# A change to a kernel

A Trainium2 kernel in raw Bass. Each change is traced through the code before it is run; then its result is given, and at the end why.

## The inputs

From the reference program:

~~~python
kernel_name = 'mk_perceiver_d1_seqx_r4_6a655e'
~~~

The reference program's inputs, by name, type and shape:

~~~text
x: float32 [32, 64, 256]
ctx_1024: float32 [32, 1601, 256]
L0_attn_Wr: float32 [256, 256]
L0_attn_Wk: float32 [256, 256]
L0_attn_Wv: float32 [256, 256]
L0_attn_Ww: float32 [256, 256]
L0_attn_Wo: float32 [256, 256]
L0_ffn_gate_w: float32 [8, 256]
L0_ffn_w1: float32 [8, 704, 256]
L0_ffn_w2: float32 [8, 256, 704]
L0_ffn_w3: float32 [8, 704, 256]
L0_ffn_sw1: float32 [704, 256]
L0_ffn_sw2: float32 [256, 704]
L0_ffn_sw3: float32 [704, 256]
~~~

## The kernel

This version passes the check below. Parts that the changes do not touch are left out, as marked.

~~~python
from contextlib import ExitStack
import numpy as np
import concourse.bass as bass
from concourse import mybir
F32 = mybir.dt.float32
F16 = mybir.dt.float16
I32 = mybir.dt.int32
U32 = mybir.dt.uint32
ALU = mybir.AluOpType
ACT = mybir.ActivationFunctionType
AX = mybir.AxisListType
P = 128
B, T, D = 32, 64, 256
N = 1601
KC = D // P
TILES = B * T // P
SEGS = 8
L = -(-N // SEGS)
GB = P // SEGS
GROUPS = B // GB
STEPS = T + SEGS - 1
SLOTS = STEPS + 1
W = L + 1
BIG = 1e30
QC = 2 * L
QUARTERS = SEGS // 2
HC = 2 * QC
UNITS = QUARTERS * TILES
GUNITS = UNITS // GROUPS
GTILES = TILES // GROUPS
LOADS = 2 * TILES
CT = -(-N // P)
CTH = -(-CT // 2)
ROWS_RING = 5
HD = 16
CH = 512
CHUNKS = B * T // CH
CTILES = CH // P
E, HID = 8, 704
HH = HID // 2
HC3 = -(-HH // P)
FULL = HH // P
CB = 4
CODES = -(-STEPS // CB)
MOE_TILES = 2 * TILES + E - 1
EPS_LN = 1e-5
EPS_RMS = float(np.finfo(np.float32).eps)
BELOW = 1.0 - 2.0 ** -24
MID = N + 1
NONE = -16384.0
LW = L + 1
DISTS = 4
HALF_RSQRT_MAGIC = float(0x5F3759DF - 0x00800000)
QB = 32 // SEGS
LEFT = [lane + 1 if lane % SEGS < SEGS - 1 else lane - SEGS + 1 for lane in range(32)]
RIGHT = [lane - 1 if lane % SEGS else lane + SEGS - 1 for lane in range(32)]
FIRST_LANE = [lane // SEGS * SEGS + SEGS - 1 for lane in range(32)]
SPAN = SEGS * L
FAR_ROW = QB * SPAN
LANE_STEP = FAR_ROW - L
FAR_BASE = 31 * LANE_STEP + SPAN
FAR_SIZE = 103 * FAR_ROW
LN_INCS = 2 * CTILES + 1 + 6 + CTILES
STEP_INCS = 2 + 3 * (STEPS - 1)
GATE_OWN = 6 + 2 * CTILES + 1 + 2 + 3
LATENTS_AT = {6: 1, 13: 2, 20: 3}
SHAPED = 13
BACK_INCS = 1 + 3 * STEPS + (STEPS - T)
def bc(ap, n, at):
    ap = ap.unsqueeze(at)
    return ap.to_broadcast([n if k == at else s for k, s in enumerate(ap.shape)])
class Tally:
    def __init__(self):
        self.n = 0
    def __call__(self, by=1):
        self.n += by
        return self.n
def interleave(main, other, each):
    for n, _ in enumerate(main):
        for _ in range(each(n)):
            next(other, None)
    run(other)
def beside(main, other, each):
    for n, _ in enumerate(main):
        for _ in range(each(n)):
            next(other, None)
        yield
    yield from other
def together(*parts):
    parts = list(parts)
    while parts:
        for part in list(parts):
            try:
                next(part)
            except StopIteration:
                parts.remove(part)
        yield
def run(steps):
    for _ in steps:
        pass
def chain(*parts):
    for part in parts:
        yield from part
def unit_rows(u):
    return min(N, (u % QUARTERS + 1) * QC) - u % QUARTERS * QC
def pair_of(pair):
    return 2 * pair, 2 * pair + 1
def ctx_slot(n):
    return n % 4 if n < LOADS // GROUPS else n % 2
def ctx_value(n):
    half = LOADS // GROUPS
    use = n // 4 if n < half else half // 4 + (n - half) // 2
    return 32 * (use + 1)
def code_width(q):
    return min(CB, STEPS - q * CB)
def scan_value(g, step):
    return g * STEP_INCS + 2 + 3 * step
def code_value(g, q, done):
    return 5 * g * CODES + max(5 * q - 1, 0) + done
def codes_end(g, q):
    return 5 * g * CODES + min(5 * q + 9, 5 * CODES)
def dist_slot_value(u):
    return 32 * (u // DISTS + 1)
def rows_value(n):
    return sum(16 if m // 2 % 2 == 0 else 32 for m in range(n % ROWS_RING, n + 1, ROWS_RING))
def behind_second(n):
    if n < 6:
        return 0
    if n < 33:
        return min((n - 6) % 4, 1)
    if n < STEPS:
        return 1
    if n < STEPS + 21:
        return min((n - STEPS) % 3, 1)
    return 1 if n % 4 == 0 else 0
def shared_beside(n):
    return 1 if n % 5 in (1, 3) else 0
def half_chunks(n):
    return range(n % 2 * CTH, min(CT, (n % 2 + 1) * CTH))
def next_half(n):
    return [n + 2] if (n + 2) // (2 * GTILES) == n // (2 * GTILES) else []
def first_halves(pair):
    return [2 * pair, 2 * pair + 1] if pair % GTILES == 0 else []
def rec_order(others):
    yield from others
RUNS = [[("shared", t) for t in range(0, 4)], [("shared", t) for t in range(4, 8)],
        [("shared", t) for t in range(8, 12)], [("routed", t) for t in range(MOE_TILES)], [("shared", t) for t in range(12, 16)]]
FIRST = [sum(len(r) for r in RUNS[:n]) for n in range(len(RUNS))]
UNIT_OF = {unit: FIRST[n] + j for n, r in enumerate(RUNS) for j, unit in enumerate(r)}
def build(nc, x, ctx_nat, ctx_tr, wr_t, wk, wv_t, ww_t, wo_t, gate_t, w1_t, w3_t, w2_t, out):
    stack = ExitStack()
    with stack:
        sem = lambda name: stack.enter_context(nc.semaphore(name))
        psum = [stack.enter_context(nc.psum_tensor(f"bank{i}", [P, 512], F32)) for i in range(8)]
        latents2 = nc.dram_tensor("latents2", (B * T, D), F32).ap()
        kept_terms = nc.dram_tensor("kept_terms", (P, CT * P), F16).ap()
        spaced = nc.dram_tensor("spaced", (GB // QB * FAR_SIZE,), F32).ap()
        sorted_out = nc.dram_tensor("sorted_out", (MOE_TILES * P, D), F32).ap()
        cursor = [nc.sbuf_base + (-nc.sbuf_base) % 32]
        def place(name, free, dt=F32):
            size = int(np.prod(free)) * mybir.dt.size(dt)
            at = cursor[0]
            cursor[0] += size + (-size) % 32
            assert cursor[0] <= nc.sbuf_usable_end, (name, cursor[0], nc.sbuf_usable_end)
            return nc.alloc_sbuf_tensor_at(name, [P] + list(free), dt, offset=at)
        def zone(size):
            at = cursor[0]
            cursor[0] += size + (-size) % 32
            return at
        ident = place("ident", [P])
        ones = place("ones", [P])
        before = place("before", [P])
        blocks = place("blocks", [P])
        row2 = place("row2", [LW], F16)
        lane_i = place("lane_i", [1], I32)
        seg_i = place("seg_i", [1], I32)
# ... lines 177 to 183 left out
        lane_b, pick, own = place("lane_b", [1], I32), place("pick", [SEGS]), place("own", [GB], F16)
# ... lines 185 to 192 left out
        after = cursor[0]
# ... lines 194 to 206 left out
        TABLE = SLOTS * W * 4
        PATH = ROWS_RING * CTH * D * 4 + 3 * CTH * P * 4 + GB * T * 2 + CT * P * 2
        HALF_TILES = 2 * (2 * HH + HC3 * P) * 4
        table_at = [zone(max(TABLE, PATH + HALF_TILES)), zone(TABLE)]
        work_at = cursor[0]
        W_UP, W_DN = 2 * KC * HID * 4, 2 * HC3 * D * 4
        end_at = nc.sbuf_usable_end // 32 * 32
        kept_at = end_at - (W_UP + W_DN + 2 * KC * CH * 4)
        def at(offset):
            cursor[0] = offset
        at(lat_at)
        latT = place("latT", [KC, B * T])
        table, code = [], []
        for g in range(GROUPS):
            at(table_at[g])
            table.append(place(f"table{g}", [SLOTS, W]))
            at(table_at[g])
            code.append(place(f"code{g}", [SLOTS, 2 * W], F16))
        at(table_at[1])
        lat, latn = place("lat", [TILES, D]), [place(f"latn{i}", [CTILES, D]) for i in range(2)]
        more_ctxT = [place(f"ctxT{i}", [2, KC, HC]) for i in (2, 3)]
        assert cursor[0] <= table_at[1] + TABLE
        far = place("far", [SPAN])
        assert cursor[0] <= table_at[1] + TABLE
        at(table_at[1])
        made_terms = place("made_terms", [CT * P], F16)
        made_low, made_high = place("made_low", [CT * P]), place("made_high", [CT * P], F16)
        assert cursor[0] <= table_at[1] + TILES * D * 4
        at(work_at)
        col_min, least = place("col_min", [L]), place("least", [CB, LW])
        passes = [place(f"passes{i}", [CB, LW], F16) for i in range(2)]
        steps = [place(f"steps{i}", [CB, LW], F16) for i in range(2)]
        align_end = work_at + 6 * CB * L * 4 - 2624
        assert cursor[0] <= align_end
        ctxT = [place(f"ctxT{i}", [2, KC, HC]) for i in range(2)] + more_ctxT
        sq = [place(f"sq{i}", [2, KC, QC]) for i in range(2)]
        z = [place(f"z{i}", [QC]) for i in range(2)]
        root = [place(f"root{i}", [QC]) for i in range(2)]
        root2 = [place(f"root2{i}", [QC]) for i in range(2)]
        slope = [place(f"slope{i}", [QC]) for i in range(2)]
        dist = [place(f"dist{i}", [QC]) for i in range(DISTS)]
        at(table_at[0])
        rows_c = [place(f"rows_c{i}", [CTH, D]) for i in range(ROWS_RING)]
        on_path = [place(f"on_path{i}", [CTH, P]) for i in range(3)]
        path_terms, row_terms = place("path_terms", [GB, T], F16), place("row_terms", [CT * P], F16)
        assert cursor[0] <= table_at[0] + PATH
        at(table_at[0] + PATH)
        act_s = [place(f"act_s{i}", [HH]) for i in range(2)]
        hid = [place(f"hid{i}", [HH]) for i in range(2)]
        hidT = [place(f"hidT{i}", [HC3, P]) for i in range(2)]
# ... lines 257 to 297 left out
        built, set_up = sem("built"), sem("set_up")
# ... lines 299 to 302 left out
        cleared, squared, ctx_read, product = sem("cleared"), sem("squared"), sem("ctx_read"), sem("product")
        z_dve, z_act, rooted, refined = sem("z_dve"), sem("z_act"), sem("rooted"), sem("refined")
        slope_dve, slope_act, dist_done = sem("slope_dve"), sem("slope_act"), sem("dist_done")
        dist_out = [sem(f"dist_out{i}") for i in range(DISTS)]
        filled, padded, table_in = sem("filled"), sem("padded"), sem("table_in")
        step_done, coded, barred, back_done, termed, spread = (
            sem(n) for n in ("step_done", "coded", "barred", "back_done", "termed", "spread"))
        numbered, shaped, terms_kept, terms_in = sem("numbered"), sem("shaped"), sem("terms_kept"), sem("terms_in")
# ... lines 311 to 327 left out
        src_crossed, src_turned = sem("src_crossed"), sem("src_turned")
        upped, silued, hid_done, hid_crossed, hidT_act, hidT_dve, downed, y_done = (
            sem(n) for n in ("upped", "silued", "hid_done", "hid_crossed", "hidT_act", "hidT_dve", "downed", "y_done"))
        y_out = [sem(f"y_out{i}") for i in range(2)]
        back_in = [sem(f"back_in{t}") for t in range(TILES)]
        shared_added, result = sem("shared_added"), sem("result")
        BUILT = 18
        SET_UP = 12
        TABLE_IN = 16 * GTILES
        PADDED = 16 * 2 * GB
        x_tiles = x.rearrange("b t d -> (b t) d").rearrange("(n p) d -> p n d", p=P)
        out_tiles = out.rearrange("b t d -> (b t) d").rearrange("(n p) d -> p n d", p=P)
        counts, totals = psum[5][:, 0:TILES * E], psum[5][:, TILES * E:2 * TILES * E]
        places = psum[5][:, 2 * TILES * E:2 * TILES * E + MOE_TILES]
        def path_bank(n, part):
            return psum[2 + n % 2 * 4 + part]
        def shared_x(t, k):
            return h2T[t // CTILES % 2][:, k, t % CTILES * P:(t % CTILES + 1) * P]
        def gpsimd_program(e):
# ... lines 347 to 351 left out
            e.affine_select(out=ident[:, :], in_=ident[:, :], compare_op=ALU.not_equal, fill=1.0, base=0,
                            pattern=[[-1, P]], channel_multiplier=1).then_inc(built, 1)
            e.iota(lane_i[:, :], [[0, 1]], base=0, channel_multiplier=1).then_inc(built, 1)
            iota(row1[:, :], [[1, L]], 1, 0).then_inc(built, 1)
            iota(inject[:, :], [[1, STEPS]], 0, 0).then_inc(built, 1)
            iota(expert_io[:, :], [[1, GB]], 0, 0).then_inc(built, 1)
            e.memset(blocks[:, :], 1.0).then_inc(built, 1)
            e.wait_ge(built, 7)
# ... lines 360 to 367 left out
                            pattern=[[1, P]], channel_multiplier=-1).then_inc(built, 1)
            e.memset(ones[:, :], 1.0).then_inc(built, 1)
            e.memset(tiny[:, :], 1e-30).then_inc(built, 1)
            e.memset(magic[:, :], HALF_RSQRT_MAGIC).then_inc(built, 1)
            for i in range(2):
                e.memset(passes[i][:, :, L:LW], 0.0).then_inc(built, 1)
                e.memset(steps[i][:, :, L:LW], 0.0).then_inc(built, 1)
            def clear_table(g):
                tb = table[g]
                e.memset(tb[:, 0:2, :], BIG).then_inc(cleared, 1)
            e.memset(far[:, :], BIG).then_inc(filled, 1)
            e.memset(dist[QUARTERS - 1][:, N - (QUARTERS - 1) * QC:QC], BIG).then_inc(filled, 1)
            clear_table(0)
            e.wait_ge(bb_done, TILES)
            iota(made_low[:, :], [[2, CT * P]], 2 - MID, 0).then_inc(numbered, 1)
            e.wait_ge(lat_turned, 2 * CHUNKS)
            e.wait_ge(bb_done, TILES)
            e.wait_ge(product, GUNITS)
            e.wait_ge(dist_done, GUNITS)
            e.wait_ge(terms_kept, 16)
            e.wait_ge(padded, PADDED)
            clear_table(1)
            e.wait_ge(gate_own, GATE_OWN * CHUNKS)
# ... lines 391 to 394 left out
            def load_source(k):
                e.indirect_dma_start(
                    out=src[k % 3][:, :], out_offset=None, in_=latents2[:, :],
                    in_offset=bass.IndirectOffsetOnAxis(ap=order[:, k:k + 1], axis=0)).then_inc(src_in[k % 3], 16)
            e.wait_ge(order_known, 3)
            e.wait_ge(latents2_out, 16 * CHUNKS)
# ... lines 401 to 407 left out
            e.wait_ge(downed, 2 * UNIT_OF["routed", MOE_TILES - 1] + 2)
            for t in range(TILES):
                for k in range(2):
                    e.indirect_dma_start(
                        out=back[:, t, k, :], out_offset=None, in_=sorted_out[:, :],
                        in_offset=bass.IndirectOffsetOnAxis(ap=slot_i[:, t, k:k + 1], axis=0)).then_inc(back_in[t], 16)
        def vector_program(e):
            ln_n, gate_n, slot_n = Tally(), Tally(), Tally()
            e.wait_ge(built, BUILT)
            e.tensor_scalar(seg_i[:, :], lane_i[:, :], SEGS - 1, SEGS - 1, ALU.bitwise_and,
                            ALU.bitwise_xor).then_inc(set_up, 1)
            e.wait_ge(set_up, 1)
            e.tensor_copy(seg[:, :], seg_i[:, :]).then_inc(set_up, 1)
            e.wait_ge(set_up, 2)
            e.tensor_scalar(start[:, :], seg[:, :], 0.0, BIG, ALU.is_gt, ALU.mult).then_inc(set_up, 1)
            e.tensor_scalar(shift_rows[:, :], seg[:, :], float(L), -0.5 * MID, ALU.mult, ALU.add).then_inc(set_up, 1)
            e.tensor_scalar(inject[:, :], inject[:, :], seg[:, 0:1], None, ALU.subtract).then_inc(set_up, 1)
            e.tensor_scalar(last[:, :], seg[:, :], float(SEGS - 1), -20000.0, ALU.is_ge, ALU.mult).then_inc(set_up, 1)
            e.wait_ge(set_up, 6)
            e.tensor_scalar(row2[:, 0:L], row1[:, :], shift_rows[:, 0:1], 2.0, ALU.add, ALU.mult).then_inc(set_up, 1)
            e.tensor_scalar(inject[:, :], inject[:, :], float(T), 60000.0 + 2 * N - MID, ALU.is_ge, ALU.mult).then_inc(set_up, 1)
            e.wait_ge(set_up, 8)
            e.tensor_scalar(inject[:, :], inject[:, :], -60000.0, None, ALU.add).then_inc(set_up, 1)
            e.memset(row2[:, L:LW], 0.0).then_inc(set_up, 1)
            for i in range(2):
                e.tensor_scalar(passes[i][:, :, L:LW], passes[i][:, :, L:LW], last[:, 0:1], None, ALU.add).then_inc(set_up, 1)
            e.wait_ge(set_up, SET_UP)
            def layer_norm(n, from_, to):
                for t in range(CTILES):
# ... lines 437 to 468 left out
            def latents(c):
                e.wait_ge(lat_in[c], 16)
                if c >= 2:
                    e.wait_ge(lat_turned, 2 * (c - 1))
                yield from layer_norm(c, lat[:, c * CTILES:(c + 1) * CTILES, :], latn[c % 2])
                yield
            def distance_bias(u):
                pair, i, nq = u // QUARTERS, u % 2, unit_rows(u)
                e.wait_ge(product, u + 1)
                if u >= 2:
                    e.wait_ge(dist_done, u - 1)
                e.tensor_scalar(z[i][:, 0:nq], psum[u % 3][:, 0:nq], bb[:, pair:pair + 1], 0.0, ALU.add,
                                ALU.max).then_inc(z_dve, 1)
            def distance_refine(u):
                i, nq = u % 2, unit_rows(u)
                zi, sl = z[i][:, 0:nq], slope[i][:, 0:nq]
                e.wait_ge(rooted, 2 * (u + 1))
                e.tensor_tensor(zi, zi, root2[i][:, 0:nq], ALU.subtract).then_inc(refined, 1)
                if u < GUNITS:
                    e.tensor_scalar(sl.bitcast(I32), root2[i][:, 0:nq].bitcast(I32), -0.5, HALF_RSQRT_MAGIC, ALU.mult,
                                    ALU.add).then_inc(slope_dve, 1)
                    e.wait_ge(slope_dve, u + 1)
                else:
                    e.wait_ge(slope_act, u + 1 - GUNITS)
                e.wait_ge(refined, 2 * u + 1)
                e.tensor_tensor(zi, zi, sl, ALU.mult).then_inc(refined, 1)
            def distance_add(u):
                i, nq, slot = u % 2, unit_rows(u), u % DISTS
                e.wait_ge(refined, 2 * (u + 1))
                if u >= DISTS:
                    e.wait_ge(dist_out[slot], dist_slot_value(u - DISTS))
                elif slot == QUARTERS - 1:
                    e.wait_ge(filled, 2)
                e.tensor_tensor(dist[slot][:, 0:nq], root[i][:, 0:nq], z[i][:, 0:nq], ALU.add).then_inc(dist_done, 1)
            def distances(g):
                for u in range(g * GUNITS, (g + 1) * GUNITS):
                    if g == 0:
                        distance_bias(u)
                    if u > g * GUNITS:
                        distance_refine(u - 1)
                        distance_add(u - 1)
                    yield
                distance_refine(u)
                distance_add(u)
            def code_least(g, q):
                tb, k0, n = table[g], q * CB, code_width(q)
                e.scalar_tensor_tensor(least[:, 0:n, 0:L], tb[:, k0:k0 + n, 0:L], BELOW, tb[:, k0:k0 + n, 1:W], ALU.mult,
                                       ALU.min).then_inc(coded, 1)
            def code_passes(g, q):
                tb, k0, n, i = table[g], q * CB, code_width(q), q % 2
                e.wait_ge(coded, code_value(g, q, 1))
                e.tensor_tensor(passes[i][:, 0:n, 0:L], least[:, 0:n, 0:L], tb[:, k0 + 1:k0 + n + 1, 0:L],
                                ALU.is_ge).then_inc(coded, 1)
            def code_steps(g, q):
                tb, k0, n, i = table[g], q * CB, code_width(q), q % 2
                e.tensor_tensor(steps[i][:, 0:n, 0:L], least[:, 0:n, 0:L], tb[:, k0:k0 + n, 1:W],
                                ALU.is_lt).then_inc(coded, 1)
            def code_rows(g, q):
                n, i = code_width(q), q % 2
                e.wait_ge(coded, code_value(g, q, 3))
                e.tensor_tensor(steps[i][:, 0:n, :], bc(row2[:, :], n, 1), steps[i][:, 0:n, :],
                                ALU.subtract).then_inc(coded, 1)
            def code_final(g, q):
                k0, n, i = q * CB, code_width(q), q % 2
                e.wait_ge(coded, code_value(g, q, 4))
                e.wait_ge(barred, g * CODES + q + 1)
                e.tensor_tensor(code[g][:, k0:k0 + n, 0:LW], steps[i][:, 0:n, :], passes[i][:, 0:n, :],
                                ALU.add).then_inc(coded, 1)
# ... lines 537 to 550 left out
            def align(g):
                tb = table[g]
                e.wait_ge(table_in, TABLE_IN * (g + 1))
                for step in range(STEPS):
                    prev, cur = tb[:, step, :], tb[:, step + 1, :]
                    if step:
                        e.wait_ge(step_done, scan_value(g, step - 1))
                        e.stream_shuffle(cur[:, 0:1], prev[:, L:W], LEFT).then_inc(step_done, 1)
                    e.tensor_tensor(col_min[:, :], prev[:, 1:W], prev[:, 0:L], ALU.min).then_inc(step_done, 1)
                    code_piece(g, step)
                    first = start[:, 0:1] if step == 0 else cur[:, 0:1]
                    e.wait_ge(step_done, scan_value(g, step) - 1)
                    e.tensor_tensor_scan(cur[:, 1:W], col_min[:, :], cur[:, 1:W], first, ALU.min, ALU.add).then_inc(step_done, 1)
                    yield
                e.wait_ge(step_done, scan_value(g, STEPS - 1))
                for at in range(STEPS % CB, CB):
                    code_piece(g, STEPS // CB * CB + at)
# ... lines 568 to 573 left out
                done(g * BACK_INCS)
                e.memset(th[:, STEPS:SLOTS], float(2 * N - MID)).then_inc(back_done, 1)
                done()
                for step in range(STEPS - 1, -1, -1):
                    old, new = th[:, step + 1:step + 2], th[:, step:step + 1]
                    e.wait_ge(back_done, done.n)
                    e.stream_shuffle(beyond[:, L:LW], old, RIGHT).then_inc(back_done, 1)
                    e.tensor_scalar(beyond[:, 0:L], row2[:, 0:L], old, NONE, ALU.is_gt, ALU.mult).then_inc(back_done, 1)
                    if step == STEPS - 1:
# ... lines 583 to 588 left out
                        e.wait_ge(back_done, done.n)
                        e.tensor_tensor(new, new, inject[:, step:step + 1], ALU.max).then_inc(back_done, 1)
                        done()
                    yield
                assert done.n == BACK_INCS * (g + 1)
                e.wait_ge(back_done, done.n)
                path_features(g)
            def row_features():
                n = Tally()
                e.tensor_scalar(lane_b[:, :], lane_i[:, :], SEGS.bit_length() - 1, QB - 1, ALU.logical_shift_right,
                                ALU.bitwise_xor).then_inc(shaped, 1)
                e.tensor_scalar(pick[:, :], expert_io[:, 0:SEGS], seg[:, 0:1], None, ALU.is_equal).then_inc(shaped, 1)
                e.wait_ge(shaped, n(2))
                yield
                e.tensor_copy(own_b[:, :], lane_b[:, :]).then_inc(shaped, 1)
                e.tensor_tensor(pick_x[:, :], pick[:, 0:1], pick[:, 1:2], ALU.add).then_inc(shaped, 1)
                e.scalar_tensor_tensor(pick_k[:, :], pick[:, 2:3], 64.0, pick[:, 3:4], ALU.mult, ALU.add).then_inc(shaped, 1)
                e.scalar_tensor_tensor(pick_c[:, :], pick[:, 4:5], -64.0, pick[:, 5:6], ALU.mult, ALU.subtract).then_inc(shaped, 1)
                e.wait_ge(shaped, n(4))
                e.tensor_scalar(own[:, :], expert_io[:, :], own_b[:, 0:1], None, ALU.is_equal).then_inc(shaped, 1)
                n()
                yield
                e.wait_ge(numbered, 1)
                e.tensor_scalar(made_terms[:, :], made_low[:, :], pick_x[:, 0:1], pick_k[:, 0:1], ALU.mult,
                                ALU.add).then_inc(shaped, 1)
                yield
                e.tensor_tensor(made_low[:, :], made_low[:, :], made_low[:, :], ALU.mult).then_inc(shaped, 1)
                e.wait_ge(shaped, n(2))
                yield
                e.tensor_scalar(made_high[:, :], made_low[:, :], 1.0 / 64, None, ALU.mult).then_inc(shaped, 1)
                e.wait_ge(shaped, n())
                yield
                e.scalar_tensor_tensor(made_low[:, :], made_high[:, :], -64.0, made_low[:, :], ALU.mult,
                                       ALU.add).then_inc(shaped, 1)
                yield
                e.scalar_tensor_tensor(made_terms[:, :], made_high[:, :], pick[:, 4:5], made_terms[:, :], ALU.mult,
                                       ALU.add).then_inc(shaped, 1)
                e.wait_ge(shaped, n(2))
                yield
                e.scalar_tensor_tensor(made_terms[:, :], made_low[:, :], pick[:, 5:6], made_terms[:, :], ALU.mult,
                                       ALU.add).then_inc(shaped, 1)
                assert n() == SHAPED
                yield
            def path_features(g):
                n = Tally()
                n(9 * g)
                lim, lohi, low, sums = (beyond[:, 0:T + 1], beyond[:, T + 1:2 * T + 1], beyond[:, 2 * T + 1:3 * T + 1],
                                        passed[:, 0:T])
                e.stream_shuffle(lim, threshold[g][:, 0:T + 1], FIRST_LANE).then_inc(termed, 1)
                e.wait_ge(termed, n())
                e.tensor_scalar(lim, lim, float(-MID), None, ALU.max).then_inc(termed, 1)
                e.wait_ge(termed, n())
                e.tensor_tensor(lohi, beyond[:, 0:T], beyond[:, 1:T + 1], ALU.mult).then_inc(termed, 1)
                e.tensor_scalar(sums, beyond[:, 0:T], pick[:, 0:1], pick_c[:, 0:1], ALU.mult, ALU.add).then_inc(termed, 1)
                e.wait_ge(termed, n(2))
                e.tensor_scalar(high[:, :], lohi, 1.0 / 64, None, ALU.mult).then_inc(termed, 1)
                e.scalar_tensor_tensor(sums, beyond[:, 1:T + 1], pick[:, 1:2], sums, ALU.mult, ALU.add).then_inc(termed, 1)
                e.wait_ge(termed, n(2))
                e.scalar_tensor_tensor(low, high[:, :], -64.0, lohi, ALU.mult, ALU.add).then_inc(termed, 1)
                e.scalar_tensor_tensor(sums, high[:, :], pick[:, 2:3], sums, ALU.mult, ALU.subtract).then_inc(termed, 1)
                e.wait_ge(termed, n(2))
                e.scalar_tensor_tensor(feature[:, :], low, pick[:, 3:4], sums, ALU.mult, ALU.add).then_inc(termed, 1)
                e.wait_ge(termed, n())
                if g:
                    e.wait_ge(weighed, 2 * GTILES * g)
                e.tensor_tensor(path_terms[:, :, :], bc(feature[:, :], GB, 1), bc(own[:, :], T, 2), ALU.mult).then_inc(spread, 1)
            def add_rows(pairs):
                for pair in pairs:
                    for _ in range(4):
                        yield
                    e.wait_ge(rows_read, 2 * (pair + 1))
                    if pair == 0:
                        e.wait_ge(x_in, 16)
                    e.tensor_tensor(xr[:, pair, :], xr[:, pair, :], psum[pair % 2][:, 0:D], ALU.add).then_inc(added, 1)
                    yield
            def recurrence(c):
# ... lines 665 to 669 left out
                else:
                    e.wait_ge(product, UNITS)
                    e.wait_ge(dist_done, UNITS)
                yield from layer_norm(CHUNKS + 2 * c, xr[:, t0:t0 + CTILES, :], hn)
                yield
# ... lines 675 to 749 left out
            def gate_hidden(h):
                i = h % 2
                e.wait_ge(upped, 2 * h + 2)
                e.wait_ge(silued, h + 1)
                if h >= 2:
                    e.wait_ge(hid_crossed, h - 1)
                e.tensor_tensor(hid[i][:, :], psum[2 * i + 1][:, 0:HH], act_s[i][:, :], ALU.mult).then_inc(hid_done, 1)
            def turn_hidden(h):
                i, r = h % 2, HH - FULL * P
                e.wait_ge(hidT_act, h + 1)
                if h >= 2:
                    e.wait_ge(downed, h - 1)
                e.tensor_copy(hidT[i][0:r, FULL, :], psum[6][0:r, FULL * P:(FULL + 1) * P]).then_inc(hidT_dve, 1)
            def take_output(kind, t):
                n = UNIT_OF[kind, t]
                e.wait_ge(downed, 2 * n + 2)
                if kind == "shared":
                    e.tensor_tensor(xr[:, t, :], xr[:, t, :], psum[7][:, 0:D], ALU.add).then_inc(y_done, 1)
                else:
                    if t == 0:
                        e.wait_ge(placed, 2 * CHUNKS)
                    if t >= 2:
                        e.wait_ge(y_out[t % 2], 16 * (t // 2))
                    e.tensor_copy(y_sb[t % 2][:, :], psum[7][:, 0:D]).then_inc(y_done, 1)
# ... lines 774 to 786 left out
            def first_hidden(units):
                if units[0] == ("shared", 0):
                    e.wait_ge(rows_read, 2 * 8)
# ... lines 790 to 851 left out
            def slots():
# ... lines 853 to 868 left out
                e.wait_ge(slots_own, slot_n())
                e.tensor_single_scalar(tiles_i[:, :], tiles_i[:, :], 7, ALU.logical_shift_right).then_inc(slots_own, 1)
                e.wait_ge(slots_own, slot_n())
                e.tensor_copy(tiles_f[:, :], tiles_i[:, :]).then_inc(slots_own, 1)
# ... lines 873 to 898 left out
                e.tensor_single_scalar(tile_of_i[:, :, :], slot_i[:, :, :].bitcast(I32), 7,
                                       ALU.logical_shift_right).then_inc(slots_own, 1)
                e.tensor_single_scalar(place_of_i[:, :, :], slot_i[:, :, :].bitcast(I32), P - 1,
                                       ALU.bitwise_and).then_inc(slots_own, 1)
                e.wait_ge(slots_own, slot_n(2))
                e.tensor_copy(tile_of[:, :, :], tile_of_i[:, :, :]).then_inc(slots_own, 1)
# ... lines 905 to 947 left out
        def scalar_program(e):
# ... lines 949 to 965 left out
            def squares(u):
                n, q = divmod(u, 2)
                nq, i = unit_rows(u), u % 2
                e.wait_ge(ctx_in[ctx_slot(n)], ctx_value(n))
                if u >= 2:
                    e.wait_ge(product, u - 1)
                e.activation(sq[i][:, :, :, 0:nq], ctxT[ctx_slot(n)][:, :, :, q * QC:q * QC + nq],
                             ACT.Square).then_inc(squared, 1)
            def distance_roots(u):
# ... lines 975 to 978 left out
                else:
                    e.wait_ge(product, u + 1)
                    e.wait_ge(dist_done, u - 1)
                    e.activation(zi, psum[u % 3][:, 0:nq], ACT.Relu, bias=bb[:, pair:pair + 1]).then_inc(z_act, 1)
                    e.wait_ge(z_act, u - GUNITS + 1)
# ... lines 984 to 990 left out
            def distances(g):
                squares(g * GUNITS)
                for u in range(g * GUNITS, (g + 1) * GUNITS):
                    if u + 1 < (g + 1) * GUNITS:
                        squares(u + 1)
                    distance_roots(u)
                    yield
            def code_bar(g, q):
                n, i = code_width(q), q % 2
                e.wait_ge(coded, code_value(g, q, 2))
                e.activation(passes[i][:, 0:n, 0:L], passes[i][:, 0:n, 0:L], ACT.Copy, scale=NONE).then_inc(barred, 1)
            def align(g):
                for step in range(STEPS):
                    if step % CB == 2 and step > CB:
                        code_bar(g, step // CB - 1)
                    yield
                code_bar(g, CODES - 1)
                for step in range(STEPS):
                    yield
            def path_mask(n):
                m, left = on_path[n % 3], (len(half_chunks(n)) - 4) * P
                e.wait_ge(weighed, n + 1)
                if n >= 3:
                    e.wait_ge(rows_read, n - 2)
                e.activation(m[:, 0:4, :], path_bank(n, 0)[:, :].rearrange("p (c t) -> p c t", t=P), ACT.Relu).then_inc(folded, 1)
                e.activation(m[:, 4:4 + left // P, :], path_bank(n, 1)[:, 0:left].rearrange("p (c t) -> p c t", t=P),
                             ACT.Relu).then_inc(folded, 1)
                e.wait_ge(folded, 2 * n + 2)
                e.activation(m[:, 0:4 + left // P, :], m[:, 0:4 + left // P, :], ACT.Relu, bias=ones[:, 0:1],
                             scale=-1.0).then_inc(masked, 1)
            def add_rows(pairs):
                for pair in pairs:
                    for n in first_halves(pair):
                        path_mask(n)
                    yield
                    for half in range(2):
                        for n in next_half(2 * pair + half):
                            path_mask(n)
                        yield
                    yield
                    yield
            def key_weights():
                for k in range(KC):
                    e.wait_ge(ks_found, k + 1)
                    e.activation(w_ks[:, k, :], psum[4 + k][:, 0:D], ACT.Copy).then_inc(ks_done, 1)
            def norm_root(n):
                for _ in range(2):
                    yield
                e.wait_ge(ln, LN_INCS * n + 2 * CTILES + 1)
                e.activation(ln_a[:, :], ln_b[:, :], ACT.Sqrt).then_inc(ln_root, 1)
                for _ in range(4):
                    yield
# ... lines 1043 to 1084 left out
            def turn_source(t):
                e.wait_ge(src_crossed, t + 1)
                if t >= 2:
                    e.wait_ge(upped, 4 * UNIT_OF["routed", t - 2] + 4)
                e.activation(srcT[t % 2][:, :, :], psum[5][:, 0:D].rearrange("p (k n) -> p k n", k=KC),
                             ACT.Copy).then_inc(src_turned, 1)
            def silu_hidden(h):
                i = h % 2
                e.wait_ge(upped, 2 * h + 1)
                if h >= 2:
                    e.wait_ge(hid_done, h - 1)
                e.activation(act_s[i][:, :], psum[2 * i][:, 0:HH], ACT.Silu).then_inc(silued, 1)
            def turn_hidden(h):
                i = h % 2
                e.wait_ge(hid_crossed, h + 1)
                if h >= 2:
                    e.wait_ge(downed, h - 1)
                e.activation(hidT[i][:, 0:FULL, :], psum[6][:, 0:FULL * P].rearrange("p (c n) -> p c n", c=FULL),
                             ACT.Copy).then_inc(hidT_act, 1)
# ... lines 1104 to 1130 left out
                def gate(oc):
                    n = n0 + oc
                    e.wait_ge(projected, 4 * n + 1)
                    e.wait_ge(mixed, n)
                    e.activation(gate_r[:, :], psum[4][:, :], ACT.Sigmoid).then_inc(gated, 1)
                def rest(oc):
                    n = n0 + oc
                    e.wait_ge(projected, 4 * n + 2)
                    e.wait_ge(scanned, n)
                    e.activation(decay[:, :], psum[5][:, :], ACT.Sigmoid).then_inc(decayed, 1)
                    e.wait_ge(projected, 4 * n + 3)
                    e.activation(val[:, oc, :], psum[6][:, :], ACT.Copy).then_inc(valued, 1)
                def square(oc):
                    e.wait_ge(mixed, n0 + oc + 1)
                    e.activation(mix2[:, oc, :], mix[:, oc, :], ACT.Square).then_inc(mixed2, 1)
# ... lines 1146 to 1184 left out
        def tensor_program(e):
            def latents(c):
                e.wait_ge(ln, LN_INCS * (c + 1))
                for h in range(2):
                    if c:
                        e.wait_ge(lat_turned, 2 * c + h - 1)
                    for k in range(KC):
                        for j in range(2):
                            last = e.transpose(psum[6 + h][:, (2 * k + j) * P:(2 * k + j + 1) * P],
                                               latn[c % 2][:, 2 * h + j, k * P:(k + 1) * P], ident[:, :])
                    last.then_inc(lat_crossed, 1)
# ... lines 1196 to 1215 left out
            def path_weigh(n):
                pair = n // 2
                e.wait_ge(spread, pair // GTILES + 1)
                if n == 0:
                    e.wait_ge(terms_in, 16)
# ... lines 1221 to 1259 left out
            def key_weights():
                e.wait_ge(rec_in, 16 * 6)
                for k in range(KC):
                    for oc in range(KC):
                        last = e.matmul(psum[4 + k][:, oc * P:(oc + 1) * P], w_k[:, oc, k * P:(k + 1) * P], blocks[:, :],
                                        start=True, stop=True)
                    last.then_inc(ks_found, 1)
            def project(w, oc, bank):
                for k in range(KC):
                    last = e.matmul(psum[bank][:, :], w[:, k, oc * P:(oc + 1) * P], hT[:, k, :], start=(k == 0),
                                    stop=(k == KC - 1))
                last.then_inc(projected, 1)
# ... lines 1272 to 1349 left out
            def prepare(t):
                e.wait_ge(src_in[t % 3], 16 * (t // 3 + 1))
                if t:
                    e.wait_ge(src_turned, t)
                else:
                    e.wait_ge(order_known, 3)
                for k in range(KC):
                    last = e.transpose(psum[5][:, k * P:(k + 1) * P], src[t % 3][:, k * P:(k + 1) * P], ident[:, :])
                last.then_inc(src_crossed, 1)
                return e.value_load(tile_expert[0:1, t:t + 1], min_val=0, max_val=E - 1)
            def up(h, kind, t, half, ex):
                i = h % 2
                if kind == "shared":
                    e.wait_ge(h2_turned, 2 * (t // CTILES) + 2)
                    if h == 0:
                        e.wait_ge(shared_in, 16 * 6)
                        e.wait_ge(added, 8)
                        e.wait_ge(folded, 4 * GTILES)
                elif half == 0:
                    e.wait_ge(src_turned, t + 1)
# ... lines 1370 to 1387 left out
            def turn(h):
                i = h % 2
                e.wait_ge(hid_done, h + 1)
                if h:
                    e.wait_ge(hidT_act, h)
                    e.wait_ge(hidT_dve, h)
                for c in range(HC3):
                    r = min(P, HH - c * P)
                    last = e.transpose(psum[6][0:r, c * P:(c + 1) * P], hid[i][:, c * P:c * P + r], ident[:, :])
                last.then_inc(hid_crossed, 1)
# ... lines 1398 to 1445 left out
            def last_recurrence():
                c, t0, n0 = CHUNKS - 1, TILES - CTILES, KC * (CHUNKS - 1)
                first = [2 * UNIT_OF["shared", t] for t in range(8, 12)]
                def rise(unit):
                    for half in range(2):
                        up(first[unit] + half, "shared", 8 + unit, half, None)
                def cross(unit):
                    for half in range(2):
                        turn(first[unit] + half)
                def fall(unit):
                    for half in range(2):
                        down(first[unit] + half, "shared", 8 + unit, half, None)
# ... lines 1458 to 1470 left out
                for oc in range(KC):
# ... lines 1472 to 1481 left out
                    else:
                        e.wait_ge(hidT_act, first[0] + 2)
                        e.wait_ge(hidT_dve, first[0] + 2)
                    project(w_v, oc, 6)
                    e.wait_ge(kv_done, n) if oc else e.wait_ge(y_done, 8)
                    project(w_ks, oc, 7)
                e.wait_ge(gated, n0 + KC)
# ... lines 1489 to 1553 left out
        def sync_program(e):
            def load_ctxT(n):
                i, pair, half = ctx_slot(n), n // 2, n % 2
                c0, c1 = half * HC, min(N, (half + 1) * HC)
                for b in range(2):
                    e.dma_start(ctxT[i][:, b, :, 0:c1 - c0],
                                ctx_tr[pair_of(pair)[b]].rearrange("(k p) i -> p k i", p=P)[:, :, c0:c1]).then_inc(ctx_in[i], 16)
            def following(n):
                later = [m for m in range(n + 1, LOADS) if ctx_slot(m) == ctx_slot(n)]
                return later[:1]
# ... lines 1564 to 1577 left out
            def load_up(tile_, n, signal):
                for m, source in enumerate((w1_t, w3_t)):
                    e.dma_start(tile_[:, m, :, :], source[n].rearrange("(k p) n -> p k n", p=P)).then_inc(signal, 16)
            def load_dn(tile_, n, signal):
                for half in range(2):
                    r0 = half * HH
                    e.dma_start(tile_[:, half * HC3:half * HC3 + FULL, :],
                                w2_t[n, r0:r0 + FULL * P, :].rearrange("(k p) n -> p k n", p=P)).then_inc(signal, 16)
                    e.dma_start(tile_[0:HH - FULL * P, half * HC3 + FULL, :],
                                w2_t[n, r0 + FULL * P:r0 + HH, :]).then_inc(signal, 16)
            def store_latents2(c):
                t0 = c * CTILES
                e.wait_ge(ln, LN_INCS * (CHUNKS + 2 * c + 2))
                e.dma_start(latents2.rearrange("(n p) d -> p n d", p=P)[:, t0:t0 + CTILES, :],
                            hn[:, :, :]).then_inc(latents2_out, 16)
            def in_quadrant(b):
                return b % GB // QB * FAR_SIZE + FAR_BASE + b % QB * (SPAN - SEGS * FAR_ROW)
            def pad_distance(b):
                for row in (1 - SEGS, T):
                    e.dma_start(bass.AP(spaced.tensor, in_quadrant(b) + row * FAR_ROW, [[FAR_ROW, SEGS - 1], [1, SPAN]]),
                                far[0:SEGS - 1, :]).then_inc(padded, 16)
            def store_distance(u):
                pair, q = divmod(u, QUARTERS)
                i = u % DISTS
                e.wait_ge(dist_done, u + 1)
                if u == GUNITS:
                    e.wait_ge(table_in, TABLE_IN)
                for b in range(2):
                    e.dma_start(bass.AP(spaced.tensor, in_quadrant(pair_of(pair)[b]) + q * QC, [[FAR_ROW, T], [1, QC]]),
                                dist[i][b * T:(b + 1) * T, :]).then_inc(dist_out[i], 16)
            def load_table(pair):
                g, first = pair // GTILES, 2 * pair % GB
                lane = 32 - SEGS * (first % QB + 2)
                part = first // QB * 32 + lane
                e.wait_ge(padded, PADDED)
                e.wait_ge(cleared, g + 1)
                for i in range(DISTS):
                    e.wait_ge(dist_out[i], dist_slot_value(QUARTERS * pair + i))
                e.dma_start(table[g][part:part + 2 * SEGS, 1:1 + STEPS, 1:1 + L],
                            bass.AP(spaced.tensor, first // QB * FAR_SIZE + SPAN + lane * LANE_STEP,
                                    [[LANE_STEP, 2 * SEGS], [FAR_ROW, STEPS], [1, L]])).then_inc(table_in, 16)
            for c in range(CHUNKS):
                e.dma_start(lat[:, c * CTILES:(c + 1) * CTILES, :],
                            x_tiles[:, c * CTILES:(c + 1) * CTILES, :]).then_inc(lat_in[c], 16)
            for n in range(4):
                load_ctxT(n)
            e.wait_ge(filled, 1)
            for b in range(GB):
                pad_distance(b)
            for u in range(UNITS):
                if u % 2:
                    for m in following(u // 2):
                        e.wait_ge(ctx_read, u + 1)
                        e.wait_ge(squared, u + 1)
                        load_ctxT(m)
                if u % GUNITS:
                    store_distance(u - 1)
                    if u % QUARTERS == 1 and u % GUNITS > QUARTERS:
# ... lines 1636 to 1639 left out
                if u == GUNITS - 1:
                    e.wait_ge(shaped, SHAPED)
                    e.dma_start(kept_terms[:, :], made_terms[:, :]).then_inc(terms_kept, 16)
            e.wait_ge(product, UNITS)
# ... lines 1644 to 1647 left out
            for n in range(ROWS_RING):
                load_rows(n)
            e.wait_ge(dist_done, UNITS)
            for i in range(DISTS):
                e.wait_ge(dist_out[i], dist_slot_value(UNITS - DISTS + i))
            for tile_, source in ((w_k, wk), (w_r, wr_t), (w_v, wv_t), (w_w, ww_t), (w_o, wo_t), (w_g, gate_t)):
                e.dma_start(tile_[:, :, :], source.rearrange("(k p) n -> p k n", p=P)).then_inc(rec_in, 16)
            def add_rows(pairs):
                for pair in pairs:
                    yield
                    for half in range(2):
                        for b in range(2):
                            load_rows(4 * pair + 2 * half + b + ROWS_RING)
                        yield
                    yield
                    yield
            def recurrence(c):
                for _ in range(6 + 2 + 3 * KC + 2 + 6):
                    yield
                store_latents2(c)
                yield
# ... lines 1669 to 1699 left out
def kernel(x, ctx_1024, L0_attn_Wr, L0_attn_Wk, L0_attn_Wv, L0_attn_Ww, L0_attn_Wo, L0_ffn_gate_w,
# ... lines 1701 to 1711 left out
    aps = [nc.dram_tensor(n, a.shape, mybir.dt.from_np(a.dtype), kind="ExternalInput").ap() for n, a in arrays.items()]
    result = nc.dram_tensor("out_dram", (B, T, D), F32, kind="ExternalOutput").ap()
# ... lines 1714 to 1716 left out
~~~

## The check

Each version is built for the chip and then run in the instruction-level simulator with its race detector on. The run must end, and the outputs must be finite and agree with the reference within bounds. A version can fail by a data race, a semaphore race, a deadlock, NaN or inf, wrong values, a read of memory that it has not written, or a refusal by the build. The simulator fills memory that was never written with NaN and refuses most reads of bytes that still belong to an earlier tile.

## Change 1, to the kernel above

~~~diff
--- before.py
+++ after.py
@@ -51,15 +51,11 @@
 LW = L + 1
 DISTS = 4
 HALF_RSQRT_MAGIC = float(0x5F3759DF - 0x00800000)
-QB = 32 // SEGS
-LEFT = [lane + 1 if lane % SEGS < SEGS - 1 else lane - SEGS + 1 for lane in range(32)]
-RIGHT = [lane - 1 if lane % SEGS else lane + SEGS - 1 for lane in range(32)]
-FIRST_LANE = [lane // SEGS * SEGS + SEGS - 1 for lane in range(32)]
-SPAN = SEGS * L
-FAR_ROW = QB * SPAN
-LANE_STEP = FAR_ROW - L
-FAR_BASE = 31 * LANE_STEP + SPAN
-FAR_SIZE = 103 * FAR_ROW
+LEFT = [lane - 1 if lane % SEGS else lane + SEGS - 1 for lane in range(32)]
+RIGHT = [lane + 1 if lane % SEGS < SEGS - 1 else lane - SEGS + 1 for lane in range(32)]
+FIRST_LANE = [lane // SEGS * SEGS for lane in range(32)]
+LANE = STEPS * W
+PAD = (SEGS - 1) * W
 LN_INCS = 2 * CTILES + 1 + 6 + CTILES
 STEP_INCS = 2 + 3 * (STEPS - 1)
 GATE_OWN = 6 + 2 * CTILES + 1 + 2 + 3
@@ -154,7 +150,7 @@
         psum = [stack.enter_context(nc.psum_tensor(f"bank{i}", [P, 512], F32)) for i in range(8)]
         latents2 = nc.dram_tensor("latents2", (B * T, D), F32).ap()
         kept_terms = nc.dram_tensor("kept_terms", (P, CT * P), F16).ap()
-        spaced = nc.dram_tensor("spaced", (GB // QB * FAR_SIZE,), F32).ap()
+        spaced = nc.dram_tensor("spaced", (P, LANE), F32).ap()
         sorted_out = nc.dram_tensor("sorted_out", (MOE_TILES * P, D), F32).ap()
         cursor = [nc.sbuf_base + (-nc.sbuf_base) % 32]
         def place(name, free, dt=F32):
@@ -226,7 +222,7 @@
         lat, latn = place("lat", [TILES, D]), [place(f"latn{i}", [CTILES, D]) for i in range(2)]
         more_ctxT = [place(f"ctxT{i}", [2, KC, HC]) for i in (2, 3)]
         assert cursor[0] <= table_at[1] + TABLE
-        far = place("far", [SPAN])
+        far = place("far", [PAD])
         assert cursor[0] <= table_at[1] + TABLE
         at(table_at[1])
         made_terms = place("made_terms", [CT * P], F16)
@@ -244,7 +240,7 @@
         root = [place(f"root{i}", [QC]) for i in range(2)]
         root2 = [place(f"root2{i}", [QC]) for i in range(2)]
         slope = [place(f"slope{i}", [QC]) for i in range(2)]
-        dist = [place(f"dist{i}", [QC]) for i in range(DISTS)]
+        dist = [place(f"dist{i}", [1 + QC]) for i in range(DISTS)]
         at(table_at[0])
         rows_c = [place(f"rows_c{i}", [CTH, D]) for i in range(ROWS_RING)]
         on_path = [place(f"on_path{i}", [CTH, P]) for i in range(3)]
@@ -334,7 +330,7 @@
         BUILT = 18
         SET_UP = 12
         TABLE_IN = 16 * GTILES
-        PADDED = 16 * 2 * GB
+        PADDED = 16 * 2
         x_tiles = x.rearrange("b t d -> (b t) d").rearrange("(n p) d -> p n d", p=P)
         out_tiles = out.rearrange("b t d -> (b t) d").rearrange("(n p) d -> p n d", p=P)
         counts, totals = psum[5][:, 0:TILES * E], psum[5][:, TILES * E:2 * TILES * E]
@@ -374,9 +370,11 @@
                 e.memset(steps[i][:, :, L:LW], 0.0).then_inc(built, 1)
             def clear_table(g):
                 tb = table[g]
-                e.memset(tb[:, 0:2, :], BIG).then_inc(cleared, 1)
+                e.memset(tb[:, 0:1, :], BIG).then_inc(cleared, 1)
             e.memset(far[:, :], BIG).then_inc(filled, 1)
-            e.memset(dist[QUARTERS - 1][:, N - (QUARTERS - 1) * QC:QC], BIG).then_inc(filled, 1)
+            for i in range(DISTS):
+                e.memset(dist[i][:, 0:1], BIG).then_inc(filled, 1)
+            e.memset(dist[QUARTERS - 1][:, 1 + N - (QUARTERS - 1) * QC:1 + QC], BIG).then_inc(filled, 1)
             clear_table(0)
             e.wait_ge(bb_done, TILES)
             iota(made_low[:, :], [[2, CT * P]], 2 - MID, 0).then_inc(numbered, 1)
@@ -414,8 +412,7 @@
         def vector_program(e):
             ln_n, gate_n, slot_n = Tally(), Tally(), Tally()
             e.wait_ge(built, BUILT)
-            e.tensor_scalar(seg_i[:, :], lane_i[:, :], SEGS - 1, SEGS - 1, ALU.bitwise_and,
-                            ALU.bitwise_xor).then_inc(set_up, 1)
+            e.tensor_single_scalar(seg_i[:, :], lane_i[:, :], SEGS - 1, ALU.bitwise_and).then_inc(set_up, 1)
             e.wait_ge(set_up, 1)
             e.tensor_copy(seg[:, :], seg_i[:, :]).then_inc(set_up, 1)
             e.wait_ge(set_up, 2)
@@ -497,9 +494,9 @@
                 e.wait_ge(refined, 2 * (u + 1))
                 if u >= DISTS:
                     e.wait_ge(dist_out[slot], dist_slot_value(u - DISTS))
-                elif slot == QUARTERS - 1:
-                    e.wait_ge(filled, 2)
-                e.tensor_tensor(dist[slot][:, 0:nq], root[i][:, 0:nq], z[i][:, 0:nq], ALU.add).then_inc(dist_done, 1)
+                else:
+                    e.wait_ge(filled, DISTS + 2)
+                e.tensor_tensor(dist[slot][:, 1:1 + nq], root[i][:, 0:nq], z[i][:, 0:nq], ALU.add).then_inc(dist_done, 1)
             def distances(g):
                 for u in range(g * GUNITS, (g + 1) * GUNITS):
                     if g == 0:
@@ -595,8 +592,8 @@
                 path_features(g)
             def row_features():
                 n = Tally()
-                e.tensor_scalar(lane_b[:, :], lane_i[:, :], SEGS.bit_length() - 1, QB - 1, ALU.logical_shift_right,
-                                ALU.bitwise_xor).then_inc(shaped, 1)
+                e.tensor_single_scalar(lane_b[:, :], lane_i[:, :], SEGS.bit_length() - 1,
+                                       ALU.logical_shift_right).then_inc(shaped, 1)
                 e.tensor_scalar(pick[:, :], expert_io[:, 0:SEGS], seg[:, 0:1], None, ALU.is_equal).then_inc(shaped, 1)
                 e.wait_ge(shaped, n(2))
                 yield
@@ -1590,40 +1587,35 @@
                 e.wait_ge(ln, LN_INCS * (CHUNKS + 2 * c + 2))
                 e.dma_start(latents2.rearrange("(n p) d -> p n d", p=P)[:, t0:t0 + CTILES, :],
                             hn[:, :, :]).then_inc(latents2_out, 16)
-            def in_quadrant(b):
-                return b % GB // QB * FAR_SIZE + FAR_BASE + b % QB * (SPAN - SEGS * FAR_ROW)
-            def pad_distance(b):
-                for row in (1 - SEGS, T):
-                    e.dma_start(bass.AP(spaced.tensor, in_quadrant(b) + row * FAR_ROW, [[FAR_ROW, SEGS - 1], [1, SPAN]]),
-                                far[0:SEGS - 1, :]).then_inc(padded, 16)
+            def overlapping(ap):
+                return bass.AP(ap.tensor, ap.offset, [list(ap.ap[0]), [L, 2], [1, W]])
             def store_distance(u):
                 pair, q = divmod(u, QUARTERS)
                 i = u % DISTS
                 e.wait_ge(dist_done, u + 1)
+                if u == 0:
+                    e.wait_ge(padded, PADDED)
                 if u == GUNITS:
                     e.wait_ge(table_in, TABLE_IN)
                 for b in range(2):
-                    e.dma_start(bass.AP(spaced.tensor, in_quadrant(pair_of(pair)[b]) + q * QC, [[FAR_ROW, T], [1, QC]]),
-                                dist[i][b * T:(b + 1) * T, :]).then_inc(dist_out[i], 16)
+                    at_lane = pair_of(pair)[b] % GB * SEGS * LANE + 2 * q * (LANE + W)
+                    e.dma_start(bass.AP(spaced.tensor, at_lane, [[W, T], [LANE + W, 2], [1, W]]),
+                                overlapping(dist[i][b * T:(b + 1) * T, :])).then_inc(dist_out[i], 16)
             def load_table(pair):
-                g, first = pair // GTILES, 2 * pair % GB
-                lane = 32 - SEGS * (first % QB + 2)
-                part = first // QB * 32 + lane
-                e.wait_ge(padded, PADDED)
+                g, part = pair // GTILES, 2 * pair % GB * SEGS
                 e.wait_ge(cleared, g + 1)
                 for i in range(DISTS):
                     e.wait_ge(dist_out[i], dist_slot_value(QUARTERS * pair + i))
-                e.dma_start(table[g][part:part + 2 * SEGS, 1:1 + STEPS, 1:1 + L],
-                            bass.AP(spaced.tensor, first // QB * FAR_SIZE + SPAN + lane * LANE_STEP,
-                                    [[LANE_STEP, 2 * SEGS], [FAR_ROW, STEPS], [1, L]])).then_inc(table_in, 16)
+                e.dma_start(table[g][part:part + 2 * SEGS, 1:SLOTS, :].rearrange("p r c -> p (r c)"),
+                            spaced[part:part + 2 * SEGS, :]).then_inc(table_in, 16)
             for c in range(CHUNKS):
                 e.dma_start(lat[:, c * CTILES:(c + 1) * CTILES, :],
                             x_tiles[:, c * CTILES:(c + 1) * CTILES, :]).then_inc(lat_in[c], 16)
             for n in range(4):
                 load_ctxT(n)
             e.wait_ge(filled, 1)
-            for b in range(GB):
-                pad_distance(b)
+            e.dma_start(spaced[:, 0:PAD], far[:, :]).then_inc(padded, 16)
+            e.dma_start(spaced[:, T * W:LANE], far[:, :]).then_inc(padded, 16)
             for u in range(UNITS):
                 if u % 2:
                     for m in following(u // 2):
~~~

### Trace

1. Hunks in order.
 - Constants: `QB`, `SPAN`, `FAR_*` and `LANE_STEP` go. `LEFT`, `RIGHT` and `FIRST_LANE` are mirrored. `LANE = STEPS * W` and `PAD = (SEGS - 1) * W` arrive.
 - DRAM `spaced` becomes (128, LANE); `far` is PAD wide; `dist` becomes [1 + QC]; `PADDED` becomes 32.
 - GpSimd: `clear_table` covers row 0 only; four memsets of `dist[i][:, 0:1]` are added on `filled`; the tail memset moves by one.
 - Vector: `seg_i` and `lane_b` lose their XOR; `distance_add` waits `filled` at DISTS + 2 and writes columns 1:1+nq.
 - Sync: two pad DMAs replace 32; store and load use the new addresses; the wait on `padded` moves from load to store.

2. Numbers: L=201, W=202, STEPS=71, SLOTS=72, QC=402, LANE=14342, PAD=1414, T*W=12928, and LANE-12928=1414. Both pad slices therefore match `far[:, :]` at [128,1414].

3. Space. `far` shrinks from 6432 to 5656 bytes. `dist` grows from 1608 to 1612 bytes, and both round up to 1632 under the 32-byte rounding in `place`. No later address moves.

4. Does the lane mirror stay consistent? Before, seg = (lane&7)^7, so seg s-1 sat at lane+1 and seg 0 at lane 7 of each eight. Now seg = lane&7, seg s-1 is at lane-1, and seg 0 wraps to lane+7, which is seg 7. `LEFT` gives lane-1, or lane+7 when lane%8 is 0. `RIGHT` gives lane+1, or lane-7 from seg 7. `FIRST_LANE` gives lane//8*8, which is seg 0. All three agree with the new `seg`; `start`, `inject`, `last`, `row2` and `pick` are computed from `seg`.

5. Batch mapping. `lane_b` was (lane>>3)^3 because the old load put batch 0 at lanes 24..31. The new load uses `part = 2 * pair % GB * SEGS`: pair 0 fills lanes 0..15, pair 7 lanes 112..127, pair 8 lanes 0..15 of table 1. Batch b%16 is at lanes 8b..8b+7, and lane>>3 is b. `own` compares that with `expert_io` 0..15, so it agrees. `path_weigh` is partly left out; it contracts over partitions against `own` and `pick` terms, both of which follow the new order. `tensor_single_scalar` with a shift or AND on int32 is used elsewhere in the same program, and the increments on `set_up` and `shaped` keep their counts.

6. Store address. `at_lane` = b*8*LANE + 2q*(LANE+W), pattern [[202,64],[14544,2],[1,202]]. Seg 2q+j, row t lands in lane 8b+2q+j, table step t+2q+j. First: b=0, q=0, t=0 is lane 0, step 0. Middle: q=1, j=1, t=10 is lane 3, step 13. Last: b=15, q=3, j=1, t=63 is lane 127, step 70, final element 70*202+201=14341, which is LANE-1. In bounds, and no destination element is named twice.

7. Source. `overlapping` reads [L,2],[1,W] in each partition: 0..201 and 201..402, inside 403 columns. Partitions come from dim 0 alone, and later dims stay inside the row, which is what the Trainium skill's DMA page requires; that page also allows a source to repeat. Shapes are [64,2,202] on both sides.

8. Are the values the same? Seg 2q gets dist elements 1..201 in columns 1..201, and seg 2q+1 gets 202..402. `unit_rows(3)` is 395, data fill 1:396, and the tail memset starts at 1+1601-1206=396 and runs to 403. Columns 396..402 are BIG, seven cells, matching 1608-1601.

9. Column 0 is now overwritten by the load. Could it spoil the recurrence? For step>=1 the `stream_shuffle(cur[:, 0:1], ...)` replaces it before the scan and before it is read as `prev`. Only table row 1 (step 0) keeps it. There seg 0 holds dist[0][:,0], which is BIG, and segs 1..7 hold padding from row 0, which is BIG. Before, row 1 column 0 was BIG from `tb[:, 0:2, :]`. Odd segs' finite value in column 0 sits at step 1 or later, where the shuffle erases it. The values match.

10. Is every loaded cell written? Lane s has data in steps s..s+63; pads cover 0..6 and 64..70. Steps 7..63 lie inside s..s+63 for s=0..7. Lane 0 step 64 and lane 7 step 0 are pad. Coverage is complete. Row 0 of the table comes from `clear_table`, and rows 1..71 in all columns come from the load. `table[g][..., 1:SLOTS, :]` is contiguous per partition, 14342 elements, 57368 bytes, below the 64 KiB row named by the skill's descriptor text.

11. Pads and data overlap in DRAM. Does anything order them? `if u == 0: e.wait_ge(padded, PADDED)` precedes the first store on sync; two DMAs at 16 each make 32, so only full completion passes. Later stores and loads follow on the same issuing engine, so dropping the wait in `load_table` is covered. The pads' bytes are disjoint from each other. GpSimd's `wait_ge(padded, PADDED)` before `clear_table(1)` still guards `far`.

12. `filled`: 1 (far) + 4 + 1 = 6 = DISTS + 2. Could a `dist` memset satisfy sync's `filled` 1 before `far` is complete? Each core takes its instructions in order and completion needs all eight cores, per the skill's GPSIMD page, so `far` completes first. Vector's wait for 6 at units 0..3 precedes `dist_done`, so column 0 is ordered before each store that reads it. The memsets precede GpSimd's `bb_done` wait; no cycle appears.

13. Do the BIG columns survive to unit 63? `distance_add` writes 1:1+nq only. The tail of dist[3] already had to survive across the same period at the same address. Allocations in lines 257 to 297 are left out, but group 1 units use `dist` while group 0 is aligned, and no printed tensor overlaps it.

14. Reuse of `spaced` and `dist`. Store u=32 waits `table_in` 128, eight loads of 16, so group 0's reads are finished. Group 1 rewrites the same data cells and leaves pads intact. Slot reuse still waits `dist_slot_value(u - DISTS)`, so two pairs never share one count in flight. The load waits 32*(pair+1) on all four slots, covering every cell of its 16 lanes. Table 1's load still waits `cleared` 2, after the waits that free lat, ctxT and made_terms.

15. No fault was found. The riskiest new access is the load's overwrite of column 0 together with the smaller clear; it is closed by `e.memset(dist[i][:, 0:1], BIG)` for step 0 and by the `LEFT` shuffle afterwards. The remaining risk lies in lines left out that might depend on the old lane order. The forecast is a pass.

Verdict before the run: it passes the check (chance of passing: 90 in 100).

### Result

The version passed the check. It also gave the right result on a Trainium2 chip.

## Why change 1 passed

A near version produced NaN or inf:

~~~text
NonfiniteError: spaced has 912 nan elements, 0.3974341096081439%
~~~

From that version to this one:

~~~diff
--- before.py
+++ after.py
@@ -241,5 +241,5 @@
         root2 = [place(f"root2{i}", [QC]) for i in range(2)]
         slope = [place(f"slope{i}", [QC]) for i in range(2)]
-        dist = [place(f"dist{i}", [QC]) for i in range(DISTS)]
+        dist = [place(f"dist{i}", [1 + QC]) for i in range(DISTS)]
         at(table_at[0])
         rows_c = [place(f"rows_c{i}", [CTH, D]) for i in range(ROWS_RING)]
@@ -373,5 +373,7 @@
                 e.memset(tb[:, 0:1, :], BIG).then_inc(cleared, 1)
             e.memset(far[:, :], BIG).then_inc(filled, 1)
-            e.memset(dist[QUARTERS - 1][:, N - (QUARTERS - 1) * QC:QC], BIG).then_inc(filled, 1)
+            for i in range(DISTS):
+                e.memset(dist[i][:, 0:1], BIG).then_inc(filled, 1)
+            e.memset(dist[QUARTERS - 1][:, 1 + N - (QUARTERS - 1) * QC:1 + QC], BIG).then_inc(filled, 1)
             clear_table(0)
             e.wait_ge(bb_done, TILES)
@@ -493,7 +495,7 @@
                 if u >= DISTS:
                     e.wait_ge(dist_out[slot], dist_slot_value(u - DISTS))
-                elif slot == QUARTERS - 1:
-                    e.wait_ge(filled, 2)
-                e.tensor_tensor(dist[slot][:, 0:nq], root[i][:, 0:nq], z[i][:, 0:nq], ALU.add).then_inc(dist_done, 1)
+                else:
+                    e.wait_ge(filled, DISTS + 2)
+                e.tensor_tensor(dist[slot][:, 1:1 + nq], root[i][:, 0:nq], z[i][:, 0:nq], ALU.add).then_inc(dist_done, 1)
             def distances(g):
                 for u in range(g * GUNITS, (g + 1) * GUNITS):
@@ -1586,4 +1588,6 @@
                 e.dma_start(latents2.rearrange("(n p) d -> p n d", p=P)[:, t0:t0 + CTILES, :],
                             hn[:, :, :]).then_inc(latents2_out, 16)
+            def overlapping(ap):
+                return bass.AP(ap.tensor, ap.offset, [list(ap.ap[0]), [L, 2], [1, W]])
             def store_distance(u):
                 pair, q = divmod(u, QUARTERS)
@@ -1595,7 +1599,7 @@
                     e.wait_ge(table_in, TABLE_IN)
                 for b in range(2):
-                    at_lane = pair_of(pair)[b] % GB * SEGS * LANE + 2 * q * (LANE + W) + 1
-                    e.dma_start(bass.AP(spaced.tensor, at_lane, [[W, T], [LANE + W, 2], [1, L]]),
-                                dist[i][b * T:(b + 1) * T, :].rearrange("p (s c) -> p s c", s=2)).then_inc(dist_out[i], 16)
+                    at_lane = pair_of(pair)[b] % GB * SEGS * LANE + 2 * q * (LANE + W)
+                    e.dma_start(bass.AP(spaced.tensor, at_lane, [[W, T], [LANE + W, 2], [1, W]]),
+                                overlapping(dist[i][b * T:(b + 1) * T, :])).then_inc(dist_out[i], 16)
             def load_table(pair):
                 g, part = pair // GTILES, 2 * pair % GB * SEGS
~~~

It could most easily have broken in column 0 of each 202-wide row of `spaced`. `load_table` now copies whole lanes, `spaced[part:part + 2 * SEGS, :]`, so every element must be written first. The rule comes from the check: the simulator fills memory that was never written with NaN.

The line that keeps it right is the store pattern `[[W, T], [LANE + W, 2], [1, W]]`, fed by `overlapping(...)` with runs of `W`. The extra source column exists because `dist` is `[1 + QC]`, its column 0 is set by `e.memset(dist[i][:, 0:1], BIG)`, and the sums go to `1:1 + nq`.

The near version wrote `[1, L]` from an offset of `+ 1`, so no store touched column 0. The two pads cover it in steps 0..6 and 64..70, leaving 57 steps, 7..63. Sixteen lanes times 57 is 912, the message's count; 912 of 16 * 14342 = 229472 elements is 0.3974 percent, exactly one load. The message does not name the instruction, but the counts fit the load of one pair.

In the near version the code replaces that column with the `LEFT` shuffle before use, and table row 1 holds pad there, so a chip would likely give the right result (not run).

The trace in hindsight. The forecast was right. Steps 6 and 10 decided it together: stores 202 wide in steps s..s+63, plus pads over 0..6 and 64..70, leave no cell of a loaded lane unwritten. Step 9 showed why the new column 0 values do no harm.

Step 13 is false in "at the same address": the tile starts where it did, but the tail moved from columns 395..401 to 396..402, 4 bytes later. This does not alter the outcome.

Step 5 rested on left-out lines of `path_weigh`, and step 13 on the left-out placements. The simulator pass and the correct chip result settle the doubt about lane order in step 15 for the inputs that were run.

To carry over. When a load from a DRAM scratch buffer is widened to whole rows, count the written columns of every row as well as the rows, and check that stores and pads together cover each element read, even one that later code overwrites.
